# A change to a kernel

A Trainium2 kernel in raw Bass. Each change is traced through the code before it is run; then its result is given, and at the end why.

## The inputs

From the reference program:

~~~python
kernel_name = 'mk_prb_d1_jaxref_r4_3e92ba'
~~~

The reference program's inputs, by name, type and shape:

~~~text
L0_attn_u: float32 [16, 1024, 256]
L0_attn_in_proj_w: float32 [1156, 256]
L0_attn_conv_w: float32 [640, 4]
L0_attn_conv_b: float32 [640]
L0_attn_dt_bias: float32 [4]
L0_attn_A_log: float32 [4]
L0_attn_D: float32 [4]
L0_attn_x_norm_w: float32 [256]
L0_attn_x_norm_b: float32 [256]
L0_attn_rms_w: float32 [512]
L0_attn_out_proj_w: float32 [256, 512]
L0_ffn_w_gate: float32 [704, 256]
L0_ffn_w_up: float32 [704, 256]
L0_ffn_w_down: float32 [256, 704]
~~~

## The kernel

This version passes the check below. Parts that the changes do not touch are left out, as marked.

~~~python
from contextlib import ExitStack
import concourse.bass as bass
from concourse import mybir
F32 = mybir.dt.float32
U32 = mybir.dt.uint32
ALU = mybir.AluOpType
ACT = mybir.ActivationFunctionType
AX = mybir.AxisListType
P = 128
TILES = 4
BLOCK = P * TILES
HALVES = 2
TAPS = 4
FP4 = 16
EPS = 1e-5
ROUND = 1.5 * 2.0 ** 22
EXPONENT = 0x7F800000
JUST_BELOW = 1.0 - 2.0 ** -24
SIXTH = 1.0 / 6.0
class Place:
    def __init__(self, seq, off):
        self.seq, self.off = seq, off
    def count(self, per, extra):
        return self.seq * (HALVES * per) + (self.off * per + extra)
    def plus(self, n):
        return Place(self.seq, self.off + n)
class Signal:
    def __init__(self, sem, per, unit=1):
        self.sem, self.per, self.unit = sem, per, unit
        self.credit = per * unit
    def at(self, place, n=None):
        n = self.per - 1 if n is None else n
        return self.sem, place.count(self.per * self.unit, (self.per + n + 1) * self.unit)
# ... lines 34 to 43 left out
        self.before = list(self.per)
# ... lines 45 to 50 left out
    def of(self, *name):
        return self.slot[name][0]
    def filled(self, place, *name):
        b, i = self.slot[name]
        return self.filled_sem[b], place.count(self.per[b], self.before[b] + i + 1)
    def emptied(self, place, *name):
        b, i = self.slot[name]
        signal, ahead, n = self.read_by[self.order[b][i - 1]]
        return signal.at(place.plus(ahead - (i == 0)), n)
    def setup_filled(self, n):
        b, i = self.setup[n]
        return self.filled_sem[b], i + 1
def build(nc, u, in_proj_w, conv_w, conv_b, dt_bias, A_log, D_skip, x_norm_w, x_norm_b, rms_w,
          out_proj_w, w_gate, w_up, w_down, out):
    SEQS, LEN, DIM = u.shape
    INNER = out_proj_w.shape[1]
    HEADS = A_log.shape[0]
    FF = w_gate.shape[0]
    CONV = conv_w.shape[0]
    STATE = (CONV - INNER) // 2
    KT = DIM // P
    ZT = INNER // P
    XT = CONV // P
    assert LEN == HALVES * BLOCK and INNER == HEADS * P and HEADS == ZT and 2 * STATE == P
    MT = ZT + XT + 1
    DT0 = INNER + CONV
    FT = -(-FF // P)
    FR = FF - (FT - 1) * P
    FH = FF // 2
    WB = DIM // FP4
    HB = FF // FP4
    u_rows = u.rearrange("s (f t p) d -> s f p t d", p=P, t=TILES)
    out_rows = out.rearrange("s (f t p) d -> s f p t d", p=P, t=TILES)
    with ExitStack() as ctx:
        def sb(name, shape, dt=F32):
            return ctx.enter_context(nc.sbuf_tensor(name, shape, dt))
        def sem(name):
            return ctx.enter_context(nc.semaphore(name))
# ... lines 89 to 94 left out
        after = sb("after", [P, P])
# ... lines 96 to 165 left out
        banks = [ctx.enter_context(nc.psum_tensor(f"bank{b}", [P, 512], F32)) for b in range(8)]
        jobs, turns = [], [0, 1, 2, 3, 4, 5, 6, 7]
        def job(*name):
            jobs.append((name, turns[0]))
            turns.append(turns.pop(0))
        def ffn_jobs(t):
            for j in range(2):
                job("gate", t, j)
                job("up", t, j)
# ... lines 175 to 219 left out
        scratch = xraw[:, :, :, :].rearrange("p a m i -> p (a m i)")
        assert a_end <= 4 * part and max(a_end - a_gate, MT * DIM) <= HALVES * XT * (TAPS - 1 + BLOCK)
        moves = []
        for k in range(KT):
# ... lines 224 to 243 left out
        def signal(name, per, unit=1):
            return Signal(sem(name), per, unit)
# ... lines 246 to 341 left out
        def blocks(eng, body):
            with eng.Fori(0, SEQS - 1) as seq:
                for half_ in range(HALVES):
                    body(Place(seq, half_), half_, True)
            for half_ in range(HALVES):
                body(Place(SEQS - 1, half_), half_, half_ < HALVES - 1)
# ... lines 348 to 350 left out
        def _(sp):
# ... lines 352 to 362 left out
            sp.dma_start(raw_out, out_proj_w.rearrange("(m p) d -> p m d", p=P)).then_inc(weights_in, 16)
            def body(at, h, more):
                if more:
                    nxt = at.plus(1)
                    sp.wait_ge(*out_done.at(at.plus(-1)))
                    sp.sem_inc(waited, 1)
# ... lines 369 to 382 left out
        def _(pe):
# ... lines 384 to 400 left out
            def turn(at, name, source, ready):
                for k in range(KT):
                    pe.wait_ge(*ready.at(at))
                    pe.wait_ge(*bank.emptied(at.plus(-1), "next", name, k))
                    for t in range(TILES):
                        mm = nc.tensor.transpose(banks[bank.of("next", name, k)][:, t * P:(t + 1) * P],
                                                 source[:, t, k * P:(k + 1) * P], ident[:, :])
                    mm.then_inc(bank.filled_sem[bank.of("next", name, k)], 1)
            def in_proj(at, name, col, m):
                b = bank.of(name, m)
                pe.wait_ge(*bank.emptied(at, name, m))
                for k in range(KT):
                    mm = nc.tensor.matmul(banks[b][:, :], win_t[:, k, col:col + P], u2t[:, k, :],
                                          start=(k == 0), stop=(k == KT - 1))
                mm.then_inc(bank.filled_sem[b], 1)
            def ffn_up(at, t):
                for j in range(2):
                    for name, c0 in (("gate", j * FH), ("up", FF + j * FH)):
                        b = bank.of(name, t, j)
                        pe.wait_ge(*bank.emptied(at, name, t, j))
                        for k in range(KT):
                            mm = nc.tensor.matmul(banks[b][:, 0:FH], xqt[:, k, t * P:(t + 1) * P],
                                                  wgu_t[:, k, c0:c0 + FH], start=(k == 0), stop=(k == KT - 1))
                        mm.then_inc(bank.filled_sem[b], 1)
            xv3 = xv[:, :].rearrange("p (t d) -> p t d", t=TILES)
            turn(start, "u", u2n, u2n_done)
            turn(start, "q", xv3, xq_done)
            def body(at, h, more):
                pe.wait_ge(*u2t_done.at(at))
                pe.wait_ge(*bank.emptied(at, "dt"))
# ... lines 431 to 465 left out
                def scan_out(t):
                    first = h == 0 and t == 0
                    b = bank.of("y", t)
                    pe.wait_ge(*xdt_done.at(at, t))
# ... lines 470 to 488 left out
                def h_turn(t):
                    pe.wait_ge(*hq_done.at(at, t))
                    for part_, ks in ((0, range(0, 4)), (1, range(4, FT))):
                        b = bank.of("ht", t, part_)
                        pe.wait_ge(*bank.emptied(at, "ht", t, part_))
                        for q, k in enumerate(ks):
                            w = P if k < FT - 1 else FR
                            mm = nc.tensor.transpose(banks[b][0:w, q * P:(q + 1) * P],
                                                     hv[:, t % 2, k * P:k * P + w], ident[:, :])
                        mm.then_inc(bank.filled_sem[b], 1)
                def output(t):
                    b = bank.of("sumsq", t)
                    pe.wait_ge(*gsq_done.at(at, t))
                    pe.wait_ge(*bank.emptied(at, "sumsq", t))
                    for m in range(ZT):
                        mm = nc.tensor.matmul(banks[b][:, 0:1], gsq[:, t % 2, m], ones[:, 0:1],
                                              start=(m == 0), stop=(m == ZT - 1))
                    mm.then_inc(bank.filled_sem[b], 1)
                    b = bank.of("out", t)
                    pe.wait_ge(*bank.emptied(at, "out", t))
                    for m in range(ZT):
                        nc.tensor.matmul(banks[b][:, 0:DIM], g[:, t % 2, m], wout_t[:, m, :],
                                         start=(m == 0), stop=(m == ZT - 1))
                    pe.wait_ge(*ht_done.at(at, 2 * t + 1))
                    for k in range(FT):
                        w = P if k < FT - 1 else FR
                        mm = nc.tensor.matmul(banks[b][:, DIM:2 * DIM], ht[0:w, t % 2, k, :], wdown_t[0:w, k, :],
                                              start=(k == 0), stop=(k == FT - 1))
                    mm.then_inc(bank.filled_sem[b], 1)
                scan_in(0)
                for t in range(TILES):
                    if t < TILES - 1:
                        ffn_up(at, t + 1)
                    if t == TILES - 2 and more:
                        turn(at.plus(1), "u", u2n, u2n_done)
                    if t == TILES - 1 and more:
                        turn(at.plus(1), "q", xv3, xq_done)
                    if t < TILES - 1:
                        scan_in(t + 1)
                    scan_out(t)
                    if t:
                        output(t - 1)
                    h_turn(t)
                output(TILES - 1)
            blocks(pe, body)
        @blk.scalar
        def _(act):
            for s in (xc_round, u2t_done, xqt_done, dte_done, dtl_done, xraw_done, tap3_done, decay_done, carry_done, zs_done,
                      xc_done, xd_done, sg_done, hc_done, ht_done, gsq_done):
                act.sem_inc(s.sem, s.credit)
            for dst, src in ((xw_bc, x_norm_w), (xb_bc, x_norm_b), (rw_bc, rms_w), (d_bc, D_skip), (a_bc, A_log)):
                act.dma_start(dst[:, :], src.unsqueeze(0).broadcast_to((P, src.shape[0]))).then_inc(params_in, 16)
            act.dma_start(cw[:, :, :], conv_w.rearrange("(m p) j -> p m j", p=P)).then_inc(params_in, 16)
            act.dma_start(cb[:, :], conv_b.rearrange("(m p) -> p m", p=P),
                          allow_slow_non_contiguous=True).then_inc(params_in, 16)
            act.dma_start(dtb4[:, :], dt_bias.unsqueeze(1)).then_inc(params_in, 16)
            act.wait_ge(params_in, 8 * 16)
            act.activation(a_bc[:, :], a_bc[:, :], ACT.Exp).then_inc(a_exp, 1)
            for n, (srcs, width, rows, dst) in enumerate(moves):
                if n % 2:
                    act.wait_ge(*bank.setup_filled(n))
                    act.activation(dst, banks[bank.setup[n][0]][0:rows, 0:width], ACT.Copy).then_inc(moved[1], 1)
            def turned(at, name, dst, done, guard):
                for k in range(KT):
                    b = bank.of("next", name, k)
                    act.wait_ge(*bank.filled(at.plus(-1), "next", name, k))
                    if guard is not None:
                        act.wait_ge(*guard)
                    act.activation(dst[:, k, :], banks[b][:, :], ACT.Copy).then_inc(done.sem, 1)
            def x_round(at):
                act.wait_ge(*xe_done.at(at))
                act.activation(xe[:, :], xe[:, :], ACT.Relu, bias=round_bias[:, 0:1], scale=ROUND).then_inc(xc_round.sem, 1)
            def gates(at, t):
                for j in range(2):
                    b = bank.of("gate", t, j)
                    act.wait_ge(*bank.filled(at, "gate", t, j))
                    act.wait_ge(*(h_done.at(at, 2 * t - 2 + j) if t else h_done.at(at.plus(-1), 2 * TILES - 2 + j)))
                    act.activation(sg[:, j * FH:(j + 1) * FH], banks[b][:, 0:FH], ACT.Silu).then_inc(sg_done.sem, 1)
            act.wait_ge(consts_done, 4)
            x_round(start)
            turned(start, "u", u2t, u2t_done, None)
            turned(start, "q", xqt, xqt_done, None)
            def h_round(at, t):
                act.wait_ge(*he_done.at(at, t))
                act.activation(he[:, t % 2], he[:, t % 2], ACT.Relu, bias=round_bias[:, 0:1], scale=ROUND).then_inc(hc_done.sem, 1)
            def body(at, h, more):
                if h:
                    act.wait_ge(*xraw_done.at(at.plus(-1)))
                    act.wait_ge(*tap_done.at(at.plus(-1)))
                    act.activation(xraw[:, 1, :, 0:TAPS - 1], xraw[:, 0, :, BLOCK:], ACT.Copy).then_inc(halo_done, 1)
                for n, m in enumerate(x_order):
                    b = bank.of("x", m)
                    act.wait_ge(*bank.filled(at, "x", m))
                    if n == 0:
                        act.wait_ge(*tap_done.at(at.plus(-1)))
                        act.wait_ge(*bank.filled(at.plus(-1), "score", TILES - 1))
                        act.wait_ge(*c_moved.at(at.plus(-1)))
                        act.wait_ge(*xd_done.at(at.plus(-1)))
                    act.activation(xraw[:, h, m, TAPS - 1:], banks[b][:, :], ACT.Identity,
                                   bias=bias[:, ZT + m:ZT + m + 1]).then_inc(xraw_done.sem, 1)
                    act.activation(xc[:, m, :], banks[b][:, :], ACT.Identity, bias=bias_tap[:, m:m + 1],
                                   scale=cw[:, m, TAPS - 1:TAPS]).then_inc(tap3_done.sem, 1)
                    if n == 0:
                        act.wait_ge(*minus_abs_done.at(at))
                        act.activation(dte[:, :], dtn[:, :], ACT.Exp).then_inc(dte_done.sem, 1)
                    if n == 1:
                        act.wait_ge(*one_plus_done.at(at))
                        act.activation(dtl[:, :], dtw[:, :], ACT.Ln).then_inc(dtl_done.sem, 1)
                for t in range(TILES):
                    b = bank.of("seg", t)
                    act.wait_ge(*bank.filled(at, "seg", t))
                    if t == 0:
                        act.wait_ge(*att_done.at(at.plus(-1)))
                        act.wait_ge(*bw_done.at(at.plus(-1)))
                        act.wait_ge(*ce_done.at(at.plus(-1)))
                        act.wait_ge(*kept_done.at(at.plus(-1)))
                    act.activation(decay[:, t].rearrange("p h i -> p (h i)"), banks[b][:, :], ACT.Exp).then_inc(decay_done.sem, 1)
                    b = bank.of("cum", t)
                    act.wait_ge(*bank.filled(at, "cum", t))
                    act.activation(carry[:, t].rearrange("p h i -> p (h i)"), banks[b][0:STATE, :], ACT.Exp).then_inc(carry_done.sem, 1)
                for n, m in enumerate(x_order):
                    act.wait_ge(*tap_done.at(at, (TAPS - 1) * (n + 1) - 1))
                    act.activation(xc[:, m, :], xc[:, m, :], ACT.Silu).then_inc(xc_done.sem, 1)
                gates(at, 0)
                for m in range(ZT):
                    if m == 0:
                        act.wait_ge(*yd_done.at(at.plus(-1)))
                    act.wait_ge(*xc_done.at(at, m + 1))
                    act.activation(xd[:, m, :], xc[:, m, :], ACT.Copy, scale=d_bc[:, m:m + 1]).then_inc(xd_done.sem, 1)
                for m in range(ZT):
                    b = bank.of("z", m)
                    act.wait_ge(*bank.filled(at, "z", m))
                    if m == 0:
                        act.wait_ge(*g_done.at(at.plus(-1)))
                    act.activation(zs[:, m, :], banks[b][:, :], ACT.Silu, bias=bias[:, m:m + 1]).then_inc(zs_done.sem, 1)
                    if m == 1:
                        h_round(at, 0)
                def square(t):
                    act.wait_ge(*g_done.at(at, t))
                    if t < 2:
                        act.wait_ge(*bank.filled(at.plus(-1), "sumsq", TILES - 2 + t))
                    else:
                        act.wait_ge(*bank.filled(at, "sumsq", t - 2))
                    act.activation(gsq[:, t % 2], g[:, t % 2], ACT.Square).then_inc(gsq_done.sem, 1)
                for t in range(TILES):
                    if t < TILES - 1:
                        gates(at, t + 1)
                    if t == 0 and more:
                        x_round(at.plus(1))
                    if t == TILES - 2 and more:
                        turned(at.plus(1), "u", u2t, u2t_done, bank.filled(at, "z", ZT - 1))
                    if t == TILES - 1 and more:
                        turned(at.plus(1), "q", xqt, xqt_done, bank.filled(at, "up", TILES - 1, 1))
                    if t < TILES - 1:
                        h_round(at, t + 1)
                    square(t)
                    for part_, k0, k1, rows in ((0, 0, 4, P), (1, 4, FT - 1, P), (1, FT - 1, FT, FR)):
                        b = bank.of("ht", t, part_)
                        act.wait_ge(*bank.filled(at, "ht", t, part_))
                        if t < 2:
                            act.wait_ge(*bank.filled(at.plus(-1), "out", TILES - 2 + t))
                        else:
                            act.wait_ge(*bank.filled(at, "out", t - 2))
                        c0 = (k0 - 4 * part_) * P
                        ins = act.activation(ht[0:rows, t % 2, k0:k1].rearrange("p k i -> p (k i)"),
                                             banks[b][0:rows, c0:c0 + (k1 - k0) * P], ACT.Copy)
                        if k1 != FT - 1:
                            ins.then_inc(ht_done.sem, 1)
            blocks(act, body)
        @blk.gpsimd
        def _(pool):
            for s in (rstd1_done, rstd2_done, xv_done, xq_done, da_done, da_upto_done, att_done, ce_done,
                      kept_done, hq_done, hv_done, rg_done):
                pool.sem_inc(s.sem, s.credit)
            pool.memset(raw_in[:, MT - 1], 0.0)
            pool.memset(raw_gate[:, FT - 1], 0.0)
            pool.memset(raw_up[:, FT - 1], 0.0).then_inc(zeros_done, 1)
            pool.memset(minus_half[:, :], -0.5)
            pool.memset(half[:, :], 0.5)
            pool.memset(ident[:, :], 0.0)
            pool.memset(upto[:, :], 1.0)
            pool.memset(after[:, :], 1.0)
            pool.memset(round_bias[:, :], -ROUND)
            pool.memset(ones[:, :], 1.0).then_inc(consts_done, 1)
            pool.wait_ge(consts_done, 1)
            pool.affine_select(out=ident[:, :], in_=ident[:, :], compare_op=ALU.not_equal, fill=1.0, base=0,
                               pattern=[[-1, P]], channel_multiplier=1).then_inc(consts_done, 1)
            pool.affine_select(out=upto[:, :], in_=upto[:, :], compare_op=ALU.is_ge, fill=0.0, base=0,
                               pattern=[[1, P]], channel_multiplier=-1).then_inc(consts_done, 1)
            pool.affine_select(out=after[:, :], in_=after[:, :], compare_op=ALU.is_ge, fill=0.0, base=-1,
                               pattern=[[-1, P]], channel_multiplier=1).then_inc(consts_done, 1)
            pool.wait_ge(norm_in, 1)
            pool.tensor_tensor(nsq[:, :], nsq[:, :], half[:, :], ALU.pow).then_inc(norm_root, 1)
            def roots(at):
                pool.wait_ge(*mv_done.at(at))
                pool.tensor_tensor(rstd1[:, :], ve[:, :], minus_half[:, 0:TILES], ALU.pow).then_inc(rstd1_done.sem, 1)
                pool.wait_ge(*var2_done.at(at))
                pool.tensor_tensor(rstd2[:, :], ve2[:, :], minus_half[:, 0:TILES], ALU.pow).then_inc(rstd2_done.sem, 1)
            def spread(x, n):
                return x.unsqueeze(2).broadcast_to((P, n, FP4))
            def x_over_scale(at):
                pool.wait_ge(*xscale_done.at(at))
                pool.wait_ge(*bank.filled(at.plus(-2), "next", "q", KT - 1))
                pool.tensor_tensor(xv[:, :].rearrange("p (b e) -> p b e", e=FP4),
                                   xn[:, :, :].rearrange("p t (b e) -> p (t b) e", e=FP4),
                                   spread(xrs[:, :], TILES * WB), ALU.mult).then_inc(xv_done.sem, 1)
            def x_times_scale(at):
                pool.wait_ge(*xround_done.at(at))
                v = xv[:, :].rearrange("p (b e) -> p b e", e=FP4)
                pool.tensor_tensor(v, v, spread(xs[:, :], TILES * WB), ALU.mult).then_inc(xq_done.sem, 1)
            roots(start)
            pool.wait_ge(*xscale_done.at(start))
            pool.tensor_tensor(xv[:, :].rearrange("p (b e) -> p b e", e=FP4),
                               xn[:, :, :].rearrange("p t (b e) -> p (t b) e", e=FP4),
                               spread(xrs[:, :], TILES * WB), ALU.mult).then_inc(xv_done.sem, 1)
            x_times_scale(start)
            def h_over_scale(at, t):
                pool.wait_ge(*hscale_done.at(at, t))
                v = hv[:, t % 2].rearrange("p (b e) -> p b e", e=FP4)
                pool.tensor_tensor(v, v, spread(hrs[:, t % 2], HB), ALU.mult).then_inc(hv_done.sem, 1)
            def h_times_scale(at, t):
                pool.wait_ge(*hround_done.at(at, t))
                v = hv[:, t % 2].rearrange("p (b e) -> p b e", e=FP4)
                pool.tensor_tensor(v, v, spread(hs[:, t % 2], HB), ALU.mult).then_inc(hq_done.sem, 1)
            def rms_root(at, t):
                pool.wait_ge(*rq_done.at(at, t))
                pool.tensor_tensor(rg[:, t % 2:t % 2 + 1], rq[:, t % 2:t % 2 + 1], minus_half[:, 0:1],
                                   ALU.pow).then_inc(rg_done.sem, 1)
            def body(at, h, more):
                pool.wait_ge(*dt_done.at(at))
                pool.tensor_tensor(da[:, :, :], dts[:, :, :], a_bc[:, :].unsqueeze(1).broadcast_to((P, TILES, HEADS)),
                                   ALU.mult).then_inc(da_done.sem, 1)
                pool.wait_ge(*da_done.at(at))
                for t in range(TILES):
                    if t == 0:
                        pool.wait_ge(*bank.filled(at.plus(-1), "cum", TILES - 1))
                    pool.tensor_tensor(da_upto[:, t], upto[:, :].unsqueeze(1).broadcast_to((P, HEADS, P)),
                                       da[:, t].unsqueeze(2).broadcast_to((P, HEADS, P)), ALU.mult).then_inc(da_upto_done.sem, 1)
                if more:
                    roots(at.plus(1))
                h_over_scale(at, 0)
                for t in range(TILES):
                    pool.wait_ge(*scm_done.at(at, t))
                    pool.wait_ge(*decay_done.at(at, t))
                    if t < 2:
                        pool.wait_ge(*bank.filled(at.plus(-1), "state", TILES - 2 + t))
                    else:
                        pool.wait_ge(*bank.filled(at, "state", t - 2))
                    pool.tensor_tensor(att[:, t % 2], decay[:, t], scm[:, t % 2].unsqueeze(1).broadcast_to((P, HEADS, P)),
                                       ALU.mult).then_inc(att_done.sem, 1)
                    pool.wait_ge(*carry_done.at(at, t))
                    pool.wait_ge(*c_moved.at(at))
                    pool.tensor_tensor(ce[:, t % 2], carry[:, t],
                                       ct[:, t * P:(t + 1) * P].unsqueeze(1).broadcast_to((STATE, HEADS, P)),
                                       ALU.mult).then_inc(ce_done.sem, 1)
                    if t == 0 and more:
                        x_over_scale(at.plus(1))
                    h_times_scale(at, t)
                    if h or t:
                        pool.wait_ge(*state_done.at(*((at, t - 1) if t else (at.plus(-1), TILES - 1))))
                        pool.tensor_tensor(kept[:, :, :], state[:, t % 2],
                                           carry[:, t, :, P - 1:P].broadcast_to((STATE, HEADS, P)),
                                           ALU.mult).then_inc(kept_done.sem, 1)
                    else:
                        pool.sem_inc(kept_done.sem, 1)
                    if t > 1:
                        rms_root(at, t - 2)
                    if t < TILES - 1:
                        h_over_scale(at, t + 1)
                    if t == 1 and more:
                        x_times_scale(at.plus(1))
                rms_root(at, TILES - 2)
                rms_root(at, TILES - 1)
            blocks(pool, body)
        @blk.vector
        def _(dve):
            for s in (stats_done, mv_done, var2_done, rstd12_done, xn_done, u2n_done, xamax_done, xs_done, xrs_done,
                      xscale_done, xe_done, xt_done, xround_done, dtr_done, minus_abs_done, one_plus_done, lost_done, dt_rest_done, dt_done, tap_done, h_done, hamax_done, hs_done, hrs_done,
                      hscale_done, he_done, htm_done, hround_done, xdt_done, scm_done, bw_done, rq_done, mix_done,
                      out_done, yd_done, g_done, state_done):
                dve.sem_inc(s.sem, s.credit)
            chain = [0]
            def link(ins):
                chain[0] += 1
                ins.then_inc(setup_dve, 1)
                dve.wait_ge(setup_dve, chain[0])
            dve.wait_ge(weights_in, 8 * 16)
            link(dve.memset(nsq[:, 0:1], 0.0))
            link(dve.tensor_tensor(scratch[:, 0:MT * DIM], arena[:, a_in:a_out], arena[:, a_in:a_out], ALU.mult))
            link(dve.tensor_reduce(nsq[:, 0:MT], scratch[:, 0:MT * DIM].rearrange("p (m d) -> p m d", m=MT), AX.X, ALU.add))
            link(dve.tensor_tensor(scratch[:, 0:2 * INNER], arena[:, a_out:a_gate], arena[:, a_out:a_gate], ALU.mult))
            dve.tensor_reduce(nsq[:, MT:MT + 2], scratch[:, 0:2 * INNER].rearrange("p (m d) -> p m d", m=2), AX.X,
                              ALU.add).then_inc(norm_in, 1)
            q3 = raw_q.rearrange("p (b e) -> p b e", e=FP4)
            nb = (a_end - a_gate) // FP4
            link(dve.tensor_reduce(wamax[:, :], q3, AX.X, ALU.max, apply_absolute_value=True))
            link(dve.tensor_scalar(wamax[:, :], wamax[:, :], SIXTH, 1e-12, ALU.mult, ALU.max))
            link(dve.reciprocal(wrs[:, :], wamax[:, :]))
            link(dve.tensor_scalar(wrs[:, :], wrs[:, :], JUST_BELOW, None, ALU.mult))
            link(dve.tensor_tensor(q3, q3, wrs[:, :].unsqueeze(2).broadcast_to((P, nb, FP4)), ALU.mult))
            grain = scratch[:, 0:a_end - a_gate]
            link(dve.tensor_scalar(grain.bitcast(U32), raw_q.bitcast(U32), EXPONENT, None, ALU.bitwise_and))
            link(dve.tensor_scalar(grain, grain, 1.0, ROUND, ALU.max, ALU.mult))
            link(dve.tensor_tensor(raw_q, raw_q, grain, ALU.add))
            link(dve.tensor_tensor(raw_q, raw_q, grain, ALU.subtract))
            link(dve.tensor_tensor(q3, q3, wamax[:, :].unsqueeze(2).broadcast_to((P, nb, FP4)), ALU.mult))
            dve.sem_inc(raw_ready, 1)
            dve.wait_ge(norm_root, 1)
            dve.wait_ge(params_in, 8 * 16)
            link(dve.tensor_scalar(nsq[:, :], nsq[:, :], 1e-6, None, ALU.max))
            link(dve.reciprocal(nsq[:, :], nsq[:, :]))
            link(dve.tensor_scalar(nsq[:, 0:MT], nsq[:, 0:MT], float(DIM) ** -0.5, None, ALU.mult))
            link(dve.tensor_tensor(raw_in, raw_in, nsq[:, 0:MT].unsqueeze(2).broadcast_to((P, MT, DIM)), ALU.mult))
            sc3 = scratch[:, 0:MT * DIM].rearrange("p (m d) -> p m d", m=MT)
            link(dve.tensor_tensor(sc3, raw_in, xb_bc[:, :].unsqueeze(1).broadcast_to((P, MT, DIM)), ALU.mult))
            link(dve.tensor_reduce(bias[:, :], sc3, AX.X, ALU.add))
            link(dve.tensor_tensor(raw_in, raw_in, xw_bc[:, :].unsqueeze(1).broadcast_to((P, MT, DIM)), ALU.mult))
            dve.sem_inc(raw_ready, 1)
            link(dve.tensor_tensor(raw_out, raw_out, nsq[:, MT:MT + 2].unsqueeze(2).broadcast_to((P, 2, INNER)), ALU.mult))
            link(dve.tensor_tensor(raw_out, raw_out, rw_bc[:, :].unsqueeze(1).broadcast_to((P, 2, INNER)), ALU.mult))
            dve.sem_inc(raw_ready, 1)
            link(dve.memset(xraw[:, 0, :, 0:TAPS - 1], 0.0))
            tap3 = cw[:, :, TAPS - 1]
            link(dve.tensor_tensor(bias_tap[:, :], bias[:, ZT:ZT + XT], tap3, ALU.mult))
            link(dve.tensor_tensor(bias_tap[:, :], bias_tap[:, :], cb[:, :], ALU.add))
            link(dve.tensor_tensor(dtb4[:, :], dtb4[:, :], bias[0:HEADS, MT - 1:MT], ALU.add))
            dve.wait_ge(consts_done, 4)
            link(dve.tensor_scalar(diag4[:, :], ident[0:HEADS, 0:HEADS], dtb4[:, 0:1], None, ALU.mult))
            dve.sem_inc(raw_ready, 1)
            dve.wait_ge(a_exp, 1)
            link(dve.tensor_scalar(a_bc[:, :], a_bc[:, :], -1.0, None, ALU.mult))
            for n, (srcs, width, rows, dst) in enumerate(moves):
                if n % 2 == 0:
                    dve.wait_ge(*bank.setup_filled(n))
                    dve.tensor_copy(dst, banks[bank.setup[n][0]][0:rows, 0:width]).then_inc(moved[0], 1)
            dve.wait_ge(*bank.setup_filled(len(moves)))
            b = bank.setup[len(moves)][0]
            dve.tensor_copy(dtb_bc[:, :], banks[b][:, 0:HEADS]).then_inc(moved[0], 1)
            def norm_stats(at, h):
                dve.wait_ge(*loaded.at(at))
                for t in range(TILES):
                    dve.bn_stats(stats[:, t], u_in[:, h, t]).then_inc(stats_done.sem, 1)
                dve.wait_ge(*stats_done.at(at))
                dve.sem_inc(waited, 1)
                for t in range(TILES):
                    mm = dve.bn_aggr(mv[:, t], stats[:, t])
                mm.then_inc(rstd12_done.sem, 1)
                dve.wait_ge(*rstd12_done.at(at, 0))
                dve.tensor_scalar(ve[:, :], mv[:, :, 1], EPS, None, ALU.add).then_inc(mv_done.sem, 1)
            def norm_second(at):
                dve.wait_ge(*rstd1_done.at(at))
                dve.tensor_tensor(ve2[:, :], mv[:, :, 1], rstd1[:, :], ALU.mult).then_inc(xt_done.sem, 1)
                dve.wait_ge(*xt_done.at(at, 0))
                dve.tensor_tensor(ve2[:, :], ve2[:, :], rstd1[:, :], ALU.mult).then_inc(xt_done.sem, 1)
                dve.wait_ge(*xt_done.at(at, 1))
                dve.tensor_scalar(ve2[:, :], ve2[:, :], EPS, None, ALU.add).then_inc(var2_done.sem, 1)
            def norm_apply(at, h):
                dve.wait_ge(*xv_done.at(at.plus(-1)))
                for t in range(TILES):
                    ins = dve.tensor_scalar(xn[:, t], u_in[:, h, t], mv[:, t, 0:1], rstd1[:, t:t + 1], ALU.subtract, ALU.mult)
                ins.then_inc(xn_done.sem, 1)
                dve.wait_ge(*rstd2_done.at(at))
                dve.wait_ge(*xn_done.at(at))
                for t in range(TILES):
                    if t == 0 and h is not None:
                        pass
                    ins = dve.tensor_scalar(u2n[:, t], xn[:, t], rstd2[:, t:t + 1], None, ALU.mult)
                ins.then_inc(u2n_done.sem, 1)
            def x_scales(at):
                dve.tensor_reduce(xs[:, :], xn[:, :, :].rearrange("p t (b e) -> p (t b) e", e=FP4), AX.X, ALU.max,
                                  apply_absolute_value=True).then_inc(xamax_done.sem, 1)
                dve.wait_ge(*xamax_done.at(at))
                dve.tensor_scalar(xs[:, :], xs[:, :], SIXTH, 1e-12, ALU.mult, ALU.max).then_inc(xs_done.sem, 1)
                dve.wait_ge(*xs_done.at(at))
                dve.reciprocal(xrs[:, :], xs[:, :]).then_inc(xrs_done.sem, 1)
                dve.wait_ge(*xrs_done.at(at))
                dve.tensor_scalar(xrs[:, :], xrs[:, :], JUST_BELOW, None, ALU.mult).then_inc(xscale_done.sem, 1)
            def x_exponent(at):
                dve.wait_ge(*xv_done.at(at))
                dve.tensor_scalar(xe[:, :].bitcast(U32), xv[:, :].bitcast(U32), EXPONENT, None,
                                  ALU.bitwise_and).then_inc(xe_done.sem, 1)
            def x_to_grid(at):
                dve.wait_ge(*xc_round.at(at))
                dve.scalar_tensor_tensor(out=xv[:, :], in0=xe[:, :], scalar=ROUND, in1=xv[:, :], op0=ALU.add,
                                         op1=ALU.add).then_inc(xt_done.sem, 1)
                dve.wait_ge(*xt_done.at(at, 2))
                dve.scalar_tensor_tensor(out=xv[:, :], in0=xe[:, :], scalar=ROUND, in1=xv[:, :], op0=ALU.add,
                                         op1=ALU.subtract, reverse1=True).then_inc(xround_done.sem, 1)
            norm_stats(start, 0)
            norm_second(start)
            norm_apply(start, 0)
            x_scales(start)
            x_exponent(start)
            x_to_grid(start)
            def h_make(at, t):
                for j in range(2):
                    b = bank.of("up", t, j)
                    dve.wait_ge(*bank.filled(at, "up", t, j))
                    dve.wait_ge(*sg_done.at(at, 2 * t + j))
                    if j == 0:
                        if t < 2:
                            dve.wait_ge(*bank.filled(at.plus(-1), "ht", TILES - 2 + t, 1))
                        else:
                            dve.wait_ge(*bank.filled(at, "ht", t - 2, 1))
                    dve.tensor_tensor(hv[:, t % 2, j * FH:(j + 1) * FH], sg[:, j * FH:(j + 1) * FH], banks[b][:, 0:FH],
                                      ALU.mult).then_inc(h_done.sem, 1)
                dve.wait_ge(*h_done.at(at, 2 * t + 1))
                dve.tensor_reduce(hs[:, t % 2], hv[:, t % 2].rearrange("p (b e) -> p b e", e=FP4), AX.X, ALU.max,
                                  apply_absolute_value=True).then_inc(hamax_done.sem, 1)
                dve.wait_ge(*hamax_done.at(at, t))
                dve.tensor_scalar(hs[:, t % 2], hs[:, t % 2], SIXTH, 1e-12, ALU.mult, ALU.max).then_inc(hs_done.sem, 1)
                dve.wait_ge(*hs_done.at(at, t))
                dve.reciprocal(hrs[:, t % 2], hs[:, t % 2]).then_inc(hrs_done.sem, 1)
                dve.wait_ge(*hrs_done.at(at, t))
                dve.tensor_scalar(hrs[:, t % 2], hrs[:, t % 2], JUST_BELOW, None, ALU.mult).then_inc(hscale_done.sem, 1)
            def h_exponent(at, t):
                dve.wait_ge(*hv_done.at(at, t))
                dve.tensor_scalar(he[:, t % 2].bitcast(U32), hv[:, t % 2].bitcast(U32), EXPONENT, None,
                                  ALU.bitwise_and).then_inc(he_done.sem, 1)
            def h_to_grid(at, t):
                dve.wait_ge(*hc_done.at(at, t))
                dve.scalar_tensor_tensor(out=hv[:, t % 2], in0=he[:, t % 2], scalar=ROUND, in1=hv[:, t % 2], op0=ALU.add,
                                         op1=ALU.add).then_inc(htm_done.sem, 1)
                dve.wait_ge(*htm_done.at(at, t))
                dve.scalar_tensor_tensor(out=hv[:, t % 2], in0=he[:, t % 2], scalar=ROUND, in1=hv[:, t % 2], op0=ALU.add,
                                         op1=ALU.subtract, reverse1=True).then_inc(hround_done.sem, 1)
            def body(at, h, more):
                nxt = at.plus(1)
                dve.wait_ge(*bank.filled(at, "dt"))
                dve.tensor_tensor(dtr[:, :].rearrange("p (t h) -> p t h", t=TILES),
                                  banks[bank.of("dt")][:, 0:TILES * HEADS].rearrange("p (t h) -> p t h", t=TILES),
                                  dtb_bc[:, :].unsqueeze(1).broadcast_to((P, TILES, HEADS)), ALU.add).then_inc(dtr_done.sem, 1)
                dve.wait_ge(*dtr_done.at(at))
                dve.scalar_tensor_tensor(out=dtn[:, :], in0=dtr[:, :], scalar=-1.0, in1=dtr[:, :], op0=ALU.mult,
                                         op1=ALU.min).then_inc(minus_abs_done.sem, 1)
                dve.wait_ge(*dte_done.at(at))
                dve.tensor_scalar(dtw[:, :], dte[:, :], 1.0, None, ALU.add).then_inc(one_plus_done.sem, 1)
                dve.wait_ge(*one_plus_done.at(at))
                dve.scalar_tensor_tensor(out=dtn[:, :], in0=dtw[:, :], scalar=-1.0, in1=dte[:, :], op0=ALU.add,
                                         op1=ALU.subtract).then_inc(lost_done.sem, 1)
                dve.wait_ge(*lost_done.at(at))
                dve.scalar_tensor_tensor(out=dtr[:, :], in0=dtr[:, :], scalar=0.0, in1=dtn[:, :], op0=ALU.max,
                                         op1=ALU.subtract).then_inc(dt_rest_done.sem, 1)
                dve.wait_ge(*dt_rest_done.at(at))
                dve.wait_ge(*dtl_done.at(at))
                dve.wait_ge(*da_done.at(at.plus(-1)))
                dve.tensor_tensor(dts[:, :, :].rearrange("p t h -> p (t h)"), dtr[:, :], dtl[:, :], ALU.add).then_inc(dt_done.sem, 1)
                if h:
                    dve.wait_ge(halo_done, at.seq + 1)
                for n, m in enumerate(x_order):
                    dve.wait_ge(*xraw_done.at(at, n))
                    dve.wait_ge(*tap3_done.at(at, n))
                    for j in range(TAPS - 1):
                        dve.scalar_tensor_tensor(out=xc[:, m, :], in0=xraw[:, h, m, j:j + BLOCK], scalar=cw[:, m, j:j + 1],
                                                 in1=xc[:, m, :], op0=ALU.mult, op1=ALU.add).then_inc(tap_done.sem, 1)
                        dve.wait_ge(*tap_done.at(at, (TAPS - 1) * n + j))
                if more:
                    norm_stats(nxt, (h + 1) % 2)
                    norm_second(nxt)
                    dve.wait_ge(*bank.filled(at.plus(-1), "next", "u", KT - 1))
                    norm_apply(nxt, (h + 1) % 2)
                h_make(at, 0)
                if more:
                    x_scales(nxt)
                def scan_operands(t):
                    b = bank.of("xtok", t)
                    dve.wait_ge(*bank.filled(at, "xtok", t))
                    if t < 2:
                        dve.wait_ge(*bank.filled(at.plus(-1), "state", TILES - 2 + t))
                    else:
                        dve.wait_ge(*bank.filled(at, "state", t - 2))
                    dve.tensor_tensor(xdt[:, t % 2], banks[b][:, :].rearrange("p (h i) -> p h i", h=HEADS),
                                      dts[:, t].unsqueeze(2).broadcast_to((P, HEADS, P)), ALU.mult).then_inc(xdt_done.sem, 1)
                    b2 = bank.of("score", t)
                    dve.wait_ge(*bank.filled(at, "score", t))
                    dve.tensor_tensor(scm[:, t % 2], banks[b2][:, P:2 * P], upto[:, :], ALU.mult).then_inc(scm_done.sem, 1)
                    dve.wait_ge(*decay_done.at(at, t))
                    dve.tensor_tensor(bw[:, t % 2], banks[b2][:, 0:STATE].unsqueeze(1).broadcast_to((P, HEADS, STATE)),
                                      decay[:, t, :, P - 1:P].broadcast_to((P, HEADS, STATE)), ALU.mult).then_inc(bw_done.sem, 1)
                scan_operands(0)
                h_exponent(at, 0)
                h_to_grid(at, 0)
                if more:
                    x_exponent(nxt)
                for t in range(TILES):
                    if t < TILES - 1:
                        h_make(at, t + 1)
                        scan_operands(t + 1)
                        h_exponent(at, t + 1)
                    if t == 0 and more:
                        x_to_grid(nxt)
                    b = bank.of("y", t)
                    dve.wait_ge(*bank.filled(at, "y", t))
                    dve.wait_ge(*xd_done.at(at))
                    dve.wait_ge(*zs_done.at(at))
                    if t < 2:
                        dve.wait_ge(*bank.filled(at.plus(-1), "out", TILES - 2 + t))
                        dve.wait_ge(*gsq_done.at(at.plus(-1), TILES - 2 + t))
                    else:
                        dve.wait_ge(*bank.filled(at, "out", t - 2))
                        dve.wait_ge(*gsq_done.at(at, t - 2))
                    dve.tensor_tensor(g[:, t % 2], banks[b][:, :].rearrange("p (h i) -> p h i", h=HEADS),
                                      xd[:, :, t * P:(t + 1) * P], ALU.add).then_inc(yd_done.sem, 1)
                    dve.wait_ge(*yd_done.at(at, t))
                    dve.tensor_tensor(g[:, t % 2], g[:, t % 2], zs[:, :, t * P:(t + 1) * P], ALU.mult).then_inc(g_done.sem, 1)
                    if t < TILES - 1:
                        h_to_grid(at, t + 1)
                    b = bank.of("state", t)
                    dve.wait_ge(*bank.filled(at, "state", t))
                    psum = banks[b][0:STATE, :].rearrange("p (h i) -> p h i", h=HEADS)
                    dve.wait_ge(*kept_done.at(at, t))
                    if h == 0 and t == 0:
                        dve.tensor_copy(state[:, (t + 1) % 2], psum).then_inc(state_done.sem, 1)
                    else:
                        dve.tensor_tensor(state[:, (t + 1) % 2], psum, kept[:, :, :], ALU.add).then_inc(state_done.sem, 1)
                    if t:
                        self_rms(dve, at, t - 1)
                        output(at, h, t - 1)
                self_rms(dve, at, TILES - 1)
                output(at, h, TILES - 1)
            def self_rms(dve, at, t):
                b = bank.of("sumsq", t)
                dve.wait_ge(*bank.filled(at, "sumsq", t))
                dve.tensor_scalar(rq[:, t % 2:t % 2 + 1], banks[b][:, 0:1], 1.0 / INNER, EPS, ALU.mult,
                                  ALU.add).then_inc(rq_done.sem, 1)
            def output(at, h, t):
                b = bank.of("out", t)
                dve.wait_ge(*bank.filled(at, "out", t))
                dve.wait_ge(*rg_done.at(at, t))
                if t == 0:
                    dve.wait_ge(*stored.at(at.plus(-1)))
                dve.scalar_tensor_tensor(out=o_sb[:, h, t], in0=banks[b][:, 0:DIM], scalar=rg[:, t % 2:t % 2 + 1],
                                         in1=u_in[:, h, t], op0=ALU.mult, op1=ALU.add).then_inc(mix_done.sem, 1)
                dve.wait_ge(*mix_done.at(at, t))
                dve.tensor_tensor(o_sb[:, h, t], o_sb[:, h, t], banks[b][:, DIM:2 * DIM], ALU.add).then_inc(out_done.sem, 1)
            blocks(dve, body)
_INS = ["u", "in_proj_w", "conv_w", "conv_b", "dt_bias", "A_log", "D", "x_norm_w", "x_norm_b", "rms_w", "out_proj_w"]
_NAMES = ["L0_attn_" + n for n in _INS] + ["L0_ffn_w_gate", "L0_ffn_w_up", "L0_ffn_w_down"]
def kernel(**inputs):
    import numpy as _np
    import concourse.bacc as _bacc
    from concourse import mybir as _mybir
    from concourse.bass_utils import run_bass_kernel_spmd as _run
    nc = _bacc.Bacc("TRN2", target_bir_lowering=False, num_devices=1)
    arrays, args = {}, []
    for name in _NAMES:
        a = _np.ascontiguousarray(inputs[name])
        arrays[f"in_{name}"] = a
        args.append(nc.dram_tensor(f"in_{name}", a.shape, _mybir.dt.from_np(a.dtype), kind="ExternalInput").ap())
    shape = inputs["L0_attn_u"].shape
    args.append(nc.dram_tensor("out_0", shape, _mybir.dt.from_np(_np.dtype("float32")), kind="ExternalOutput").ap())
    build(nc, *args)
    r = _run(nc, [arrays], core_ids=[0])
    return r.results[0]["out_0"]
~~~

## The check

Each version is built for the chip and then run in the instruction-level simulator with its race detector on. The run must end, and the outputs must be finite and agree with the reference within bounds. A version can fail by a data race, a semaphore race, a deadlock, NaN or inf, wrong values, a read of memory that it has not written, or a refusal by the build. The simulator fills memory that was never written with NaN and refuses most reads of bytes that still belong to an earlier tile.

## Change 1, to the kernel above

~~~diff
--- before.py
+++ after.py
@@ -621,8 +621,7 @@
                     if m == 0:
                         act.wait_ge(*g_done.at(at.plus(-1)))
                     act.activation(zs[:, m, :], banks[b][:, :], ACT.Silu, bias=bias[:, m:m + 1]).then_inc(zs_done.sem, 1)
-                    if m == 1:
-                        h_round(at, 0)
+                h_round(at, 0)
                 def square(t):
                     act.wait_ge(*g_done.at(at, t))
                     if t < 2:
@@ -743,7 +742,6 @@
                                        ALU.mult).then_inc(ce_done.sem, 1)
                     if t == 0 and more:
                         x_over_scale(at.plus(1))
-                    h_times_scale(at, t)
                     if h or t:
                         pool.wait_ge(*state_done.at(*((at, t - 1) if t else (at.plus(-1), TILES - 1))))
                         pool.tensor_tensor(kept[:, :, :], state[:, t % 2],
@@ -753,6 +751,7 @@
                         pool.sem_inc(kept_done.sem, 1)
                     if t > 1:
                         rms_root(at, t - 2)
+                    h_times_scale(at, t)
                     if t < TILES - 1:
                         h_over_scale(at, t + 1)
                     if t == 1 and more:
@@ -974,9 +973,6 @@
                     if t < TILES - 1:
                         h_make(at, t + 1)
                         scan_operands(t + 1)
-                        h_exponent(at, t + 1)
-                    if t == 0 and more:
-                        x_to_grid(nxt)
                     b = bank.of("y", t)
                     dve.wait_ge(*bank.filled(at, "y", t))
                     dve.wait_ge(*xd_done.at(at))
@@ -991,8 +987,6 @@
                                       xd[:, :, t * P:(t + 1) * P], ALU.add).then_inc(yd_done.sem, 1)
                     dve.wait_ge(*yd_done.at(at, t))
                     dve.tensor_tensor(g[:, t % 2], g[:, t % 2], zs[:, :, t * P:(t + 1) * P], ALU.mult).then_inc(g_done.sem, 1)
-                    if t < TILES - 1:
-                        h_to_grid(at, t + 1)
                     b = bank.of("state", t)
                     dve.wait_ge(*bank.filled(at, "state", t))
                     psum = banks[b][0:STATE, :].rearrange("p (h i) -> p h i", h=HEADS)
@@ -1001,9 +995,15 @@
                         dve.tensor_copy(state[:, (t + 1) % 2], psum).then_inc(state_done.sem, 1)
                     else:
                         dve.tensor_tensor(state[:, (t + 1) % 2], psum, kept[:, :, :], ALU.add).then_inc(state_done.sem, 1)
+                    if t < TILES - 1:
+                        h_exponent(at, t + 1)
                     if t:
                         self_rms(dve, at, t - 1)
                         output(at, h, t - 1)
+                    if t < TILES - 1:
+                        h_to_grid(at, t + 1)
+                    if t == 1 and more:
+                        x_to_grid(nxt)
                 self_rms(dve, at, TILES - 1)
                 output(at, h, TILES - 1)
             def self_rms(dve, at, t):
~~~

### Trace

1. Hunks, in order.
   - ACT: `h_round(at, 0)` moves from after z 1 to after all z blocks (`he[:, 0]`, `hc_done`, z banks, `zs_done`).
   - Pool: `h_times_scale(at, t)` moves from before the `kept` block to after it and after `rms_root(at, t - 2)` (`hv[:, t % 2]`, `hq_done`, `kept_done`, `rg_done`).
   - DVE: `h_exponent(at, t + 1)` moves from before the y wait to after the state write. `h_to_grid(at, t + 1)` moves from after `g` to after `output(at, h, t - 1)`.
   - DVE: `x_to_grid(nxt)` moves from t = 0, before y, to t = 1, after `output(at, h, 0)` (`xv`, `xe`, `xt_done`, `xround_done`).

2. ACT hunk. Can z 2 or z 3 need something that only follows `h_to_grid(at, 0)`? Printed lines make z wait on `bank.filled(at, "z", m)` and, at m = 0, on `g_done.at(at.plus(-1))`. The turn order of the banks and PE's issue of z are left out, so this cannot be settled in full. Once z is done, `h_round(at, 0)` waits on `he_done` from `h_exponent(at, 0)`, which DVE issues before its t loop. No printed cycle appears.

3. Pool t = 0, first block (h = 0, more True).
   - `att` 0 and `ce` 0 come first, then `x_over_scale(nxt)`, which lets DVE pass `x_exponent(nxt)`.
   - `kept` takes `pool.sem_inc(kept_done.sem, 1)`.
   - `h_times_scale(at, 0)` waits on `hround_done` 0, which `h_to_grid(at, 0)` gives before DVE's loop.
   - `h_over_scale(at, 1)` waits on `hscale_done` from `h_make(at, 1)`, at the head of DVE t = 0.
   - All these waits can be met.

4. DVE t = 0. Can state 0 hang on the moved `h_times_scale`? `kept_done` 0 now precedes it, so no. `h_exponent(at, 1)` needs `hv_done` 1, met in step 3. `h_to_grid(at, 1)` needs `hc_done` 1. ACT reaches it at t = 0 after `gates(at, 1)` and `x_round(nxt)`, and the latter needs only `xe_done(nxt)`, already given. DVE t = 0 ends with `hround_done` 1 raised.

5. Data on the moved DVE operations: `xv` is written by `x_over_scale(nxt)`, and next touched by `x_to_grid(nxt)` behind `xc_round`. Nobody else writes `xe` or `xv` in between. `he[:, 1]` is written by `h_exponent`, rounded by ACT, then read behind `hc_done`. These orders hold through semaphores.

6. Pool t = 1. `att` 1, `ce` 1 and then `kept` 1 behind `state_done` 0 are met. `t > 1` is false, so there is no `rms_root`. `h_times_scale(at, 1)` has `hround_done` 1. `h_over_scale(at, 2)` gets its scale from `h_make(at, 2)`. Then `if t == 1 and more: x_times_scale(at.plus(1))` runs `pool.wait_ge(*xround_done.at(at))` for the next block. Pool goes no further until DVE has issued and finished the second half of `x_to_grid(nxt)`.

7. DVE t = 1. `h_make(at, 2)`, `scan_operands(2)`, `g` 1, state 1 and `h_exponent(at, 2)` can proceed on the printed waits. Then `if t:` gives `self_rms(dve, at, 0)`, which raises `rq_done` 0, and `output(at, h, 0)`, which runs `dve.wait_ge(*rg_done.at(at, 0))`. Only after that stand `h_to_grid(at, 2)` and `x_to_grid(nxt)`.

8. Who raises `rg_done` 0? Only `rms_root(at, 0)`, called in Pool's t = 2 trip under `if t > 1`. Can the credit cover it? `at` asks for `(self.per + n + 1) * self.unit` beyond earlier blocks, and the credit is `self.per * self.unit`. Block 0, n = 0 therefore needs one real increment. Pool's trip 2 follows `x_times_scale(nxt)` of trip 1 in Pool's program order, and its wait blocks what follows.

9. The ring closes: DVE waits for `rg_done` 0, from Pool trip 2. Pool, in trip 1, waits for `xround_done(nxt)`, from DVE's `x_to_grid(nxt)`, which stands behind the DVE wait. In the old order `x_to_grid(nxt)` ran in DVE t = 0, ahead of any `output`, so the ring was open.

10. Remaining place: the later position of `h_times_scale(at, t)` behind `rms_root(at, t - 2)`. At t = 2 it needs `rq_done` 0, which DVE raises in its t = 1 trip. This adds no second ring.

11. Weighing: the cycle of step 9 depends on no timing, only on two in-order instruction streams, and occurs in the first block where more is True. No printed line shows a race or bad value ahead of it. The z question of step 2 could at most add another stall. The forecast is that the run stops in block 0, with DVE and Pool waiting on each other.

Verdict before the run: it deadlocks (chance of passing: 2 in 100).

### Result

The version deadlocked.

~~~text
DeadlockException: Deadlock detected!
simulate(): machine quiescent with 14 timeline(s) still parked — deadlock:
  Core 0: PL waits for DVE, DVE waits for PL.
  The program has branches, so an instruction said to be still to come may never run.
  Core 0: PL is stuck at I-2774 (TensorTensor, kernel.py:697): xround_done (Sem135) is 2 and must be >= 3. DVE I-3572 (TensorScalarPtr, kernel.py:874) would add 1, but comes 7 instructions after I-3558, where DVE is stuck; 2 more instructions would add to it.
  Core 0: DVE is stuck at I-3558 (RegisterAlu, just before kernel.py:1020): rg_done (Sem188) is 4 and must be >= 5. PL I-2787 (TensorTensor, kernel.py:714) would add 1, but comes 7 instructions after I-2774, where PL is stuck; 15 more instructions would add to it.
  Core 0: SP is stuck at I-100 (EventSemaphore, just before kernel.py:379): out_done (Sem156) is 4 and must be >= 8. DVE I-3562 (TensorTensor, kernel.py:1023) would add 1, but comes 2 instructions after I-3558, where DVE i
~~~

## Trying a fix

Step 9 found this ring. Pool at line 697 has xround_done 2 and needs 3. DVE before line 1020 has rg_done 4 and needs 5. A repair must place x_to_grid(nxt) ahead of output(at, h, 0), still at t = 1 after the state write.

~~~diff
--- before.py
+++ after.py
@@ -998,4 +998,6 @@
                     if t < TILES - 1:
                         h_exponent(at, t + 1)
+                    if t == 1 and more:
+                        x_to_grid(nxt)
                     if t:
                         self_rms(dve, at, t - 1)
@@ -1003,6 +1005,4 @@
                     if t < TILES - 1:
                         h_to_grid(at, t + 1)
-                    if t == 1 and more:
-                        x_to_grid(nxt)
                 self_rms(dve, at, TILES - 1)
                 output(at, h, TILES - 1)
~~~

Pool's x_times_scale(nxt) gets its count before DVE waits for rg_done, so Pool reaches trip 2, where rms_root(at, 0) precedes h_times_scale(at, 2). Then output 0 and h_to_grid(at, 2) can follow. No count or buffer changes. The remaining risk is a second ring through the left-out bank order, for instance at PE's turn or the z blocks; the printed waits show none, so a pass is likely. Chance of passing: 88 in 100.

The patched version passed the check.

The run confirms that the patch cures the ring; it was not run on a chip. "A repair must place" is too strong: moving Pool's wait behind `rms_root(at, 0)` would open it too. "gets its count before DVE waits" is not guaranteed: the increment is only issued ahead of that wait. The place of `x_to_grid(nxt)` after `output(at, h, 0)` is given up. The other hunks passed only together.

## Why change 1 failed

A wait holds back everything later on its in-order engine, and two such waits close a ring when each stands ahead of the increment that the other needs. The rule comes from the code and message. The passing kernel has the same Pool wait; it was protected by DVE calling `x_to_grid(nxt)` at t = 0, before any `output` of that block. The Trainium skill, in "Debugging Trainium Hangs", names an unsatisfiable set of semaphore waits as a cause of hangs, so a chip would likely hang too (not run).

The trace in hindsight. Steps 6 to 9 decided it.

Step 5 is false in detail. It says `xv` is "next touched by `x_to_grid(nxt)`", but `x_exponent(nxt)` reads it first. It also says "Nobody else writes `xe` or `xv` in between", but `x_exponent` and ACT's `x_round` both write `xe`; `xe_done` and `xc_round` order them.

Step 2 rested on left-out lines of the z bank order. In the failing run DVE got past g 0 and its `zs_done` wait, so the z blocks of block 0 did complete. Step 10 holds: the patched version keeps `h_times_scale` behind `rms_root` and passes.

To carry over. When a producer is moved later on one in-order engine, or a consumer's wait is moved earlier, list the waits that the producer stands behind, and check that the increments for those waits do not come after the consumer's own wait, directly or through further engines.
